# A change to a kernel

A Trainium2 kernel in raw Bass for eight cores. Each change is traced through the code before it is run; then its result is given, and at the end why.

## The inputs

From the reference program:

~~~python
kernel_name = 'mk_seq_postln_d1_jaxref_1024_f1c22a'
~~~

The reference program's inputs, by name, type and shape, before any split over the cores:

~~~text
L0_attn_src: float32 [2, 8192, 1024]
L0_attn_ln1_g: float32 [1024]
L0_attn_ln1_b: float32 [1024]
L0_attn_ln2_g: float32 [1024]
L0_attn_ln2_b: float32 [1024]
L0_attn_W1: float32 [1024, 4096]
L0_attn_b1: float32 [4096]
L0_attn_W2: float32 [4096, 1024]
L0_attn_b2: float32 [1024]
L0_ffn_Wg: float32 [8, 1024]
L0_ffn_bg: float32 [8]
L0_ffn_w1: float32 [8, 2048, 1024]
L0_ffn_w2: float32 [8, 1024, 1024]
~~~

## The kernel

This version passes the check below. Parts that the changes do not touch are left out, as marked.

~~~python
import numpy as np
import ml_dtypes
import concourse.bass as bass
import concourse.mybir as mybir
from concourse.bass_utils import run_bass_kernel_spmd
F32 = mybir.dt.float32
BF16 = mybir.dt.bfloat16
I32 = mybir.dt.int32
U32 = mybir.dt.uint32
AF = mybir.ActivationFunctionType
ALU = mybir.AluOpType
AX = mybir.AxisListType
NCORES = 8
T = 2048
HALO = 256
TH = T + 2 * HALO
D = 1024
DC = 8
H = 16
S = 8192
DFF = 4096
NHC = DFF // 128
NT = T // 128
NKT = TH // 128
# ... lines 25 to 27 left out
LN_EPS = 1e-5
# ... lines 29 to 41 left out
SBUF_END = 229376 - 64
class Ctr:
    def __init__(self, nc, name):
        self.h = nc.alloc_semaphore(name)
        self.n = 0
    def inc(self, instr, k=1):
        instr.then_inc(self.h, k)
        self.n += k
        return (self.h, self.n)
    def now(self):
        return (self.h, self.n)
class Bump:
    def __init__(self, lo, hi):
        self.at, self.hi = lo, hi
    def take(self, nbytes):
        o = (self.at + 31) // 32 * 32
        self.at = o + nbytes
        assert self.at <= self.hi, (self.at, self.hi)
        return o
class Builder:
# ... lines 62 to 64 left out
        self.te, self.ve, self.se, self.sy, self.ge = nc.tensor, nc.vector, nc.scalar, nc.sync, nc.gpsimd
# ... lines 66 to 75 left out
    def wait(self, eng, *toks):
        for tok in toks:
            if tok is None:
                continue
            h, n = tok
            key = (eng.engine, id(h))
            if self.seen.get(key, 0) >= n:
                continue
            self.seen[key] = n
            eng.wait_ge(h, n)
    def dram(self):
        nc = self.nc
        def ext(name, shape, dt=F32):
            return nc.dram_tensor(name, shape, dt, kind="ExternalInput").ap()
        self.d_srcP = ext("srcP", [TH, D])
# ... lines 91 to 104 left out
        self.d_y = nc.dram_tensor("y_d", [T, D], F32, kind="Internal").ap()
        self.d_acc = nc.dram_tensor("acc_d", [T, D], F32, kind="Internal").ap()
        self.d_pw1 = nc.dram_tensor("pw1_d", [len(PRE), 128, DC, MDFF], BF16, kind="Internal").ap()
        self.d_pw2 = nc.dram_tensor("pw2_d", [len(PRE), 128, DC, D], BF16, kind="Internal").ap()
        self.d_xg = nc.dram_tensor("xg_d", [NSLOT, ROW // 2], I32, kind="Internal").ap()
    def sbuf(self):
        nc = self.nc
        def at(name, shape, dt, off):
            return nc.alloc_sbuf_tensor_at(name, shape, dt, offset=off).ap()
# ... lines 114 to 117 left out
        self.IDENT = con("ident_s", [128, 128], BF16)
# ... lines 119 to 126 left out
        self.VONES = con("vones_s", [128, NKT], BF16)
        self.CTALL = con("ctall_s", [128, NT, E], F32)
        self.NEGM = con("negm_s", [128, 1], F32)
        self.MROW = con("mrow_s", [128, 1], F32)
# ... lines 131 to 137 left out
        self.ST = [con(f"st{k}_s", [128, 12], F32) for k in range(4)]
        self.MV = [con(f"mv{k}_s", [128, 2], F32) for k in range(4)]
        self.VE = [con(f"vee{k}_s", [128, 1], F32) for k in range(4)]
        self.RS = [con(f"rs{k}_s", [128, 1], F32) for k in range(4)]
# ... lines 142 to 156 left out
        g["sl"] = con("g_sl", [128, E], F32)
        g["so"] = con("g_so", [128, 2, E], F32)
        g["sf"] = con("g_sf", [128, 2], F32)
# ... lines 160 to 162 left out
        RO = W2O + 65536
        self.W1 = at("w1_s", [128, DC, DFF], BF16, W1O)
        self.W2 = at("w2_s", [128, NHC, D], BF16, W2O)
        nb = Bump(RO, SBUF_END)
        u01 = nb.take(2 * 4096)
        g1o = nb.take(4096)
        b1o = nb.take(4096)
        self.G1 = at("g1_s", [128, D], F32, g1o)
        self.B1 = at("b1_s", [128, D], F32, b1o)
        self.UBF = at("ubf", [128, D], BF16, nb.take(2048))
        RA = nb.at
# ... lines 174 to 203 stand in the diff
        self.XT = [at(f"xt{k}", [128, DC, CAP], BF16, w.take(DC * CAP * 2)) for k in range(2)]
        self.AB = at("ab", [128, DC, CAP], BF16, w.take(DC * CAP * 2))
        c = Bump(RO, SBUF_END)
        self.XGI = [at(f"xgs{k}", [128, CT, ROW // 2], I32, c.take(CT * ROW * 2)) for k in range(2)]
        self.GA = [at(f"ga{k}", [128, D], F32, c.take(4096)) for k in range(8)]
        self.OS = [at(f"os{k}", [128, D], F32, c.take(4096)) for k in range(NOS)]
        self.SG = [at(f"sg{k}", [128, CAP], BF16, x.take(CAP * 2)) for k, x in enumerate((w, c))]
# ... lines 211 to 213 left out
        self.FX = at("fx", [128, 4, D], BF16, f.take(8192))
        self.FY = at("fy", [128, 4, D], F32, f.take(16384))
        self.FXT = at("fxt", [128, DC, 512], BF16, f.take(8192))
        self.FA = at("fa", [128, DC, 512], BF16, f.take(8192))
        self.FSG = at("fsg", [128, 512], BF16, f.take(1024))
        self.FO = at("fo", [128, D], F32, f.take(4096))
        self.PS = nc.alloc_psum_tensor("ps", [128, 8, 512], F32).ap()
        self.PSB = self.PS.bitcast(BF16)
    def sems(self):
        nc = self.nc
# ... lines 224 to 236 stand in the diff
        self.cAC = [Ctr(nc, f"c_ac{k}") for k in range(4)]
        self.cSB = [Ctr(nc, f"c_sb{k}") for k in range(2)]
        self.cXI = Ctr(nc, "c_xi")
        self.cSC = [Ctr(nc, f"c_sc{k}") for k in range(2)]
        self.cE1 = [Ctr(nc, f"c_e1{k}") for k in range(2)]
        self.cE2 = [Ctr(nc, f"c_e2{k}") for k in range(2)]
        self.cD1 = [Ctr(nc, f"c_d1{k}") for k in range(2)]
        self.cD2 = [Ctr(nc, f"c_d2{k}") for k in range(2)]
        self.cXG = [Ctr(nc, f"c_xg{k}") for k in range(2)]
        self.cGA = [Ctr(nc, f"c_ga{k}") for k in range(8)]
        self.cGS = [Ctr(nc, f"c_gs{k}") for k in range(8)]
        self.cOS = [Ctr(nc, f"c_os{k}") for k in range(NOS)]
# ... lines 249 to 254 left out
    def stats(self, k, src):
        ve, sV = self.ve, self.sV
        ve.bn_stats(self.ST[k][:, 0:6], src[:, 0:512])
        self.wait(ve, sV.inc(ve.bn_stats(self.ST[k][:, 6:12], src[:, 512:1024])))
        self.wait(ve, sV.inc(ve.bn_aggr(self.MV[k], self.ST[k])))
        return sV.inc(ve.tensor_scalar_add(self.VE[k], self.MV[k][:, 1:2], LN_EPS))
# ... lines 261 to 290 stand in the diff
            self.w1_tok = self.cW1.inc(self.ge.dma_start(out=self.W1[:, i, :], in_=r[:, i, :]), 16)
# ... lines 292 to 373 stand in the diff
                if (j, hf) == (0, 1):
                    self.wait(te, t_e4)
                mm = te.matmul(PS[:, b0 + col // 512, col % 512:col % 512 + 128],
                               self.SRCB[64 * hf:64 * hf + 64, (i + j) % 7, hp, :],
                               self.SRCB[64 * hf:64 * hf + 64, (i + 2) % 7, hp, :],
                               start=True, stop=True)
                if t_e4 is None:
                    t_e4 = sT.inc(mm)
            t_qk[n] = sT.inc(mm)
        def ex(n):
            b0 = 3 * (n % 2)
            self.wait(se, t_qk[n])
            if n >= 4:
                self.wait(se, t_pv[n - 4])
# ... lines 388 to 410 stand in the diff
            v_mk[n] = sV.inc(ve.tensor_mul(e, e, tri))
        def group(n):
            i, hp = divmod(n, 8)
            return 3 * i + hp // 3
        def pv(n):
            i, hp = divmod(n, 8)
# ... lines 417 to 429 stand in the diff
                c0 = 130 * (hp % 3) + 65 * hf
                for j in range(5):
                    mm = te.matmul(PS[:, bank, c0:c0 + 65],
                                   ES[:, n % 4, 640 * hf + 128 * j:640 * hf + 128 * j + 128],
                                   self.VTOK[:, (i + j) % 7, hp, 65 * hf:65 * hf + 65],
                                   start=(j == 0), stop=(j == 4))
            t_pv[n] = sT.inc(mm)
        def load_consts():
            for out, in_ in ((self.SUT, self.d_sut), (self.B1T, self.d_b1T), (self.MISC, self.d_misc),
                             (self.WG, self.d_wgT.rearrange("(c p) e -> p c e", p=128)),
                             (self.BG, self.d_bg.broadcast_to([128, E]))):
                self.c2_tok = self.cG1.inc(sy.dma_start(out=out, in_=in_), 16)
            self.cG1.inc(sy.dma_start(out=self.G1, in_=self.d_rows[0:1, :].broadcast_to([128, D])), 16)
            self.g1_tok = self.cG1.inc(sy.dma_start(out=self.B1, in_=self.d_rows[1:2, :].broadcast_to([128, D])), 16)
        def evict(n):
            i, hp = divmod(n, 8)
            if hp not in (2, 5, 7):
                return
            g = group(n)
            bank, k = 6 + g % 2, g % 2
            h0 = 6 * (hp // 3)
            nh = 6 if hp != 7 else 4
            base, pairs = PS.offset + 512 * bank, nh // 2
            sums = bass.AP(PS.tensor, base, [[4096, 128], [130, pairs], [129, 2]])
            vals = bass.AP(PS.tensor, base + 1, [[4096, 128], [130, pairs], [64, 2], [1, 64]])
            rd = self.RD[k][:, 0:nh].rearrange("p (c h) -> p c h", h=2)
            self.wait(ve, t_pv[n])
            self.wait(ve, sV.inc(ve.reciprocal(rd, sums)))
# ... lines 458 to 510 stand in the diff
                    self.prep_ut(t, self.vt_tok[NKT - 1], bank=2 - t)
        self.t_attn = t_pv[NU - 1]
        self.s_attn = s_ex[NU - 1]
        self.v_attn = sV.now()
    def load_u(self, t, *free):
        sy = self.sy
        self.wait(sy, self.ys_tok[t], *free)
        self.u_tok[t] = self.cU[t % 4].inc(sy.dma_start(out=self.U[t % 4], in_=self.d_y[128 * t:128 * t + 128, :]), 16)
    def load_sb(self, t, *free):
        sy = self.sy
        self.wait(sy, *free)
        self.sbl_tok[t] = self.cSB[t % 2].inc(
            sy.dma_start(out=self.SB[t % 2], in_=self.d_srcP[HALO + 128 * t:HALO + 128 * t + 128, :]), 16)
    def add_sb(self, t):
# ... lines 525 to 545 stand in the diff
        if bank == 3:
            self.wait(te, self.x_bank3)
        mm = None
        for dc in range(DC):
            mm = te.matmul(self.PSB[:, bank, 128 * dc:128 * dc + 128], src[:, 128 * dc:128 * dc + 128], self.IDENT,
                           is_transpose=True, start=True, stop=True)
        return self.sT.inc(mm)
    def prep_ut(self, t, *free, bank=3):
        se = self.se
        self.t_ut[t] = self.transpose8(self.UBF1 if t == 1 else self.UBF, self.s_ub[t], bank=bank)
        self.wait(se, self.t_ut[t], *free)
        c = 128 * (t % 2)
        self.s_ut[t] = self.sS.inc(
            se.copy(self.UT[:, :, c:c + 128], self.PSB[:, bank, :].rearrange("p (c n) -> p c n", c=DC)))
        if bank == 3:
            self.x_bank3 = self.s_ut[t]
    def post(self, t):
        ve, se, sy, sV = self.ve, self.se, self.sy, self.sV
        k, u = 2 + t % 2, self.U[t % 4]
        b = 4 + 2 * (t % 2)
        self.wait(ve, self.t_f2[t], self.s_ub[t])
        self.v_f2[t] = sV.inc(ve.tensor_add(u, u, self.PS[:, b:b + 2, :].rearrange("p b n -> p (b n)")))
        self.wait(ve, self.v_f2[t])
        p = self.rstd(k, self.stats(k, u))
        self.wait(ve, sV.inc(ve.scalar_tensor_tensor(u, u, self.MV[k][:, 0:1], self.G2, ALU.subtract, ALU.mult)))
        self.wait(ve, p, self.v_sba[t])
        self.v_sb[t] = sV.inc(ve.scalar_tensor_tensor(u, u, self.RS[k], self.SB[t % 2], ALU.mult, ALU.add))
        self.wait(ve, self.v_sb[t])
        p = self.rstd(k, self.stats(k, u))
        self.wait(ve, p)
        self.v_x1[t] = sV.inc(ve.tensor_scalar(u, u, self.MV[k][:, 0:1], self.RS[k], ALU.subtract, ALU.mult))
        self.wait(sy, self.v_x1[t])
        self.ac_tok[t] = self.cAC[t % 4].inc(sy.dma_start(out=self.d_acc[128 * t:128 * t + 128, :], in_=u), 16)
        if t + 2 < NT:
            self.load_sb(t + 2, self.v_sb[t])
    def hi_cast(self, t):
        se = self.se
        self.wait(se, self.v_x1[t], self.sc_tok.get(t - 2), self.xi_tok if t % 2 else None)
        self.s_hi[t] = self.sS.inc(se.copy(self.HI[t % 2][:, 0:D], self.U[t % 4]))
    def low(self, t):
        ve = self.ve
        self.wait(ve, self.s_hi[t], self.t_lo.get(t - 1))
        self.v_lo[t] = self.sV.inc(ve.tensor_sub(self.LO, self.U[t % 4], self.HI[t % 2][:, 0:D]))
    def gate_hi(self, t):
        se = self.se
        tok = self.transpose8(self.HI[t % 2], self.s_hi[t])
        self.wait(se, tok, self.t_glo.get(t - 1))
        self.x_bank3 = self.s_ht[t] = self.sS.inc(
            se.copy(self.HT, self.PSB[:, 3, :].rearrange("p (c n) -> p c n", c=DC)))
    def gate_lo(self, t):
        te, se = self.te, self.se
        self.wait(te, self.s_ht[t], self.v_cum.get(t - 1))
        mm = None
# ... lines 599 to 602 left out
        self.wait(se, tok, t_h)
        self.x_bank3 = self.s_lt[t] = self.sS.inc(
            se.copy(self.HT, self.PSB[:, 3, :].rearrange("p (c n) -> p c n", c=DC)))
    def gate_mm(self, t):
        te, ve, se, sV = self.te, self.ve, self.se, self.sV
        g, PS = self.G, self.PS
        self.wait(te, self.s_lt[t])
        mm = None
# ... lines 611 to 622 left out
        s_ex = self.sS.inc(se.activation(g["ex"], g["df"], AF.Exp))
# ... lines 624 to 627 left out
        sV.inc(ve.tensor_tensor(g["mm"][:, 0:1], g["ixf"][:, 0:1], g["ixf"][:, 1:2], ALU.min))
        w(ve.tensor_tensor(g["mm"][:, 1:2], g["ixf"][:, 0:1], g["ixf"][:, 1:2], ALU.max))
# ... lines 630 to 632 left out
        self.wait(ve, self.sc_tok.get(t - 2), self.xi_tok if t % 2 else self.v_hi0)
        sV.inc(ve.tensor_scalar(hii[:, W_F:W_F + 16].rearrange("p (a e) -> p a e", a=2), g["ohm"],
                                self.MISC[:, 32 + t:33 + t], BIG, ALU.mult, ALU.add))
        sV.inc(ve.tensor_scalar(hii[:, W_T:W_T + 1], self.MISC[:, 32 + t:33 + t], BIG, None, ALU.add))
        self.wait(ve, s_ex)
# ... lines 638 to 640 left out
        w(ve.tensor_mul(g["ow"], g["oh"], g["w"].unsqueeze(2).broadcast_to([128, 2, E])))
# ... lines 642 to 644 left out
    def gate_cnt(self, t):
        te, ve, ge, sV = self.te, self.ve, self.ge, self.sV
        g, PS = self.G, self.PS
# ... lines 648 to 651 left out
        t_c = self.sT.inc(te.matmul(PS[:, 2, 24:32], self.ONESB, g["ind"], start=False, stop=True,
                                    skip_group_check=True))
        self.wait(ve, t_c)
        w(ve.tensor_add(g["sl"], PS[:, 2, 16:24], self.BASEC))
        self.v_cum[t] = sV.inc(ve.tensor_add(self.BASEC, PS[:, 2, 24:32], self.BASEC))
        w(ve.tensor_mul(g["so"], g["oh"], g["sl"].unsqueeze(1).broadcast_to([128, 2, E])))
        w(ve.tensor_reduce(g["sf"], g["so"], AX.X, ALU.add))
        v_si = sV.inc(ve.tensor_copy(self.SI[t % 2], g["sf"]))
# ... lines 660 to 664 left out
    def ffn(self):
        te, ve, se, sy, ge = self.te, self.ve, self.se, self.sy, self.ge
        sT, sV, sS = self.sT, self.sV, self.sS
        self.sbl_tok, self.v_sba, self.t_f2 = {}, {}, {}
        self.v_f2, self.v_sb, self.v_x1, self.ac_tok, self.s_hi, self.v_lo = {}, {}, {}, {}, {}, {}
        self.t_lo, self.s_ht, self.s_lt, self.t_glo, self.v_ind, self.v_cum, self.sc_tok = {}, {}, {}, {}, {}, {}, {}
        self.x_bank3 = self.s_attn
        after_a = (self.t_attn, self.s_attn, self.v_attn)
        last_ys = tuple(self.ys_tok[i] for i in range(NT - 3, NT))
# ... lines 674 to 687 stand in the diff
        sV.inc(ve.memset(self.HII[1][:, 0:W_F], 0))
        v_in = sV.inc(ve.memset(self.HII[1][:, W_F:ROW // 2], int(BIG)))
        self.wait(ve, self.c2_tok)
        ve.tensor_copy(self.BASEC, self.MISC[:, 24:32])
        self.wait(ve, sV.inc(ve.tensor_copy(self.WGC[:, :, 0:E], self.WG)))
        sV.inc(ve.scalar_tensor_tensor(self.WGC[:, :, E:2 * E], self.WGC[:, :, 0:E], -1.0, self.WG,
                                       ALU.mult, ALU.add))
        lo = self.LO[0:3, :]
        self.wait(ve, self.cB2.now())
        for k in range(3):
            self.wait(ve, sV.inc(ve.tensor_copy(lo, self.B2F)))
            m = self.MISC[0:3, 16 + k:17 + k]
            if k == 0:
                sV.inc(ve.tensor_scalar(self.B2R, lo, m, None, ALU.mult))
            else:
                sV.inc(ve.scalar_tensor_tensor(self.B2R, lo, m, self.B2R, ALU.mult, ALU.add))
            self.wait(ve, sV.inc(ve.tensor_sub(self.B2F, self.B2F, lo)))
        v_b2 = sV.now()
        self.load_u(3, v_b2)
        def clear_lists():
            self.wait(se, v_in)
# ... lines 709 to 716 stand in the diff
        for b in range(NB):
            ta, tb = 2 * b, 2 * b + 1
            pa, pb = ta - 2, tb - 2
            na, nb = ta + 2, tb + 2
            more = b + 1 < NB
            self.wait(te, self.s_ut[ta], self.s_ut[tb])
            for hc in range(NHC):
                n = b * NHC + hc
                bank = n % 2
                if n >= 2:
                    self.wait(te, s_h[n - 2])
                mm = None
                for dc in range(DC):
                    mm = te.matmul(self.PS[:, bank, 0:256], self.W1[:, dc, 128 * hc:128 * hc + 128], self.UT[:, dc, :],
                                   start=(dc == 0), stop=(dc == DC - 1))
                t1 = sT.inc(mm)
                self.wait(se, t1)
# ... lines 734 to 740 stand in the diff
                        self.post(pb)
                    if hc == 1:
                        self.gate_hi(pa)
                    if hc == 4:
                        self.gate_lo(pa)
                    if hc == 10:
                        self.gate_mm(pa)
                    if hc == 12:
                        self.hi_cast(pb)
                    if hc == 14:
                        self.gate_cnt(pa)
                        self.low(pb)
                    if hc == 15:
                        self.gate_hi(pb)
                    if hc == 18:
                        self.gate_lo(pb)
                    if hc == 21:
                        self.gate_mm(pb)
                    if hc == 25:
                        self.gate_cnt(pb)
                    if hc == 28:
                        self.add_sb(ta)
                        self.add_sb(tb)
                    if hc == 26:
                        for go in precast[2 * b - 2:2 * b]:
                            go()
                    if more and hc == 2:
                        self.load_u(na, self.ac_tok[pa], self.s_hi[pa], self.v_lo[pa])
# ... lines 769 to 790 stand in the diff
                    if more and k == 0:
                        if hc == 2:
# ... lines 793 to 800 stand in the diff
                            self.prep_ut(nb)
                    if k == 1:
                        if hc == 22:
                            self.hi_cast(ta)
                            self.low(ta)
                        if not more and hc == 25:
                            self.gate_hi(ta)
                        if not more and hc == 28:
                            self.gate_lo(ta)
                self.t_f2[t] = sT.inc(mm)
# ... lines 811 to 821 left out
    def early_expert_loads(self):
        self.e1_tok, self.e2_tok = {}, {}
        for go in self.load_w1e(0, self.t_f1end):
            go()
    def precast_list(self):
        ge = self.ge
        def part(x, w, lo, hi):
            def go():
                src, dst = ((self.d_mw1, self.d_pw1), (self.d_mw2, self.d_pw2))[w]
                self.pw_tok[x] = self.cPW[x].inc(ge.dma_start(
                    out=dst[x][:, lo:hi, :],
                    in_=src[PRE[x]].rearrange("(c p) n -> p c n", p=128)[:, lo:hi, :]), 16)
            return go
# ... lines 835 to 839 left out
    def moe_entry(self):
        nc = self.nc
        te, ve, se, sy, ge = self.te, self.ve, self.se, self.sy, self.ge
        sV = self.sV
        g = self.G
        self.preload_set("silu_and_others")
        self.wait(ve, sV.now())
        self.wait(ve, sV.inc(ve.tensor_sub(g["sl"], self.BASEC, self.MISC[:, 24:32])))
        self.wait(ve, sV.inc(ve.tensor_reduce(g["df"], g["sl"], AX.X, ALU.max)))
        v_fl = sV.inc(ve.tensor_scalar(self.FLAG, g["df"], float(CAP), None, ALU.is_gt))
        for eng in (te, ve, se, sy, ge):
            self.wait(eng, v_fl)
# ... lines 852 to 858 left out
    def load_w1e(self, e, *free):
        if e in PRE:
            self.wait(self.sy, self.pw_tok[PRE.index(e)], *free)
# ... lines 862 to 864 left out
        def part(c):
            def go():
                self.wait(self.ge, *free)
                self.e1_tok[e] = self.cD1[e % 2].inc(self.ge.dma_start(
                    out=self.W1E[e % 2][:, c:c + 2, :],
                    in_=self.d_mw1[e].rearrange("(c p) n -> p c n", p=128)[:, c:c + 2, :]), 16)
            return go
        return [part(c) for c in (0, 2, 4, 6)]
    def load_w2e(self, e, *free):
        if e in PRE:
            self.wait(self.sy, self.pw_tok[PRE.index(e)], *free)
# ... lines 876 to 878 left out
        self.wait(self.ge, *free)
        self.e2_tok[e] = self.cD2[e % 2].inc(self.ge.dma_start(
            out=self.W2E[e % 2], in_=self.d_mw2[e].rearrange("(c p) n -> p c n", p=128)), 16)
    def sparse(self):
        te, ve, se, sy, ge = self.te, self.ve, self.se, self.sy, self.ge
        sT, sV, sS, sP = self.sT, self.sV, self.sS, self.sP
        PS, PSB = self.PS, self.PSB
# ... lines 886 to 889 left out
        def load_xg(e, *free):
            self.wait(sy, *free)
# ... lines 892 to 906 left out
        na = nb = 0
        def transposes(e, t):
# ... lines 909 to 911 left out
            bank = 4 + 2 * r
# ... lines 913 to 922 left out
            xt, src = self.XT[e % 2][:, :, 128 * t:128 * t + 128], PSB[:, bank, :].rearrange("p (c n) -> p c n", c=DC)
# ... lines 924 to 933 left out
        s_sg, v_a = {}, {}
        pend = []
        for e in range(E):
            k = e % 2
            for t in range(CT):
                gi = CT * e + t
                sl = gi % 8
# ... lines 941 to 943 left out
                if gi >= 8:
                    self.wait(ge, gs_tok[gi - 8], v_o.get(gi - 8))
# ... lines 946 to 952 left out
            for j in range(DC):
# ... lines 954 to 972 left out
                if n >= 2:
                    self.wait(se, v_a[n - 2])
# ... lines 975 to 987 left out
            for t in range(CT):
                gi = CT * e + t
                sl = gi % 8
# ... lines 991 to 995 left out
                for f in range(DC):
                    self.wait(te, v_a[DC * e + f])
# ... lines 998 to 1015 left out
                if e > 0:
                    q = gi % 4
                    p_r = self.rstd(q, self.stats(q, ga))
                    def finish(gi=gi, sl=sl, q=q, p_r=p_r, k=k, t=t, e=e):
                        o = gi % NOS
                        self.wait(ve, p_r, os_tok.get(gi - NOS))
# ... lines 1022 to 1039 left out
        for c in self.cOS:
            self.wait(ge, c.now())
        for c in self.cGS:
            self.wait(ge, c.now())
    def dense(self):
        nc = self.nc
        te, ve, se, sy, ge = self.te, self.ve, self.se, self.sy, self.ge
        fT, fV, fS, fP = (Ctr(nc, "f_" + x) for x in "tvsp")
        fD, fO = Ctr(nc, "f_d"), Ctr(nc, "f_o")
        PS, PSB = self.PS, self.PSB
# ... lines 1050 to 1052 left out
        for eng in (te, ve, se, sy, ge):
            self.wait(eng, *end_b)
# ... lines 1055 to 1057 left out
        for c in range(4):
            rows = self.d_acc[512 * c:512 * c + 512, :].rearrange("(t p) n -> p t n", p=128)
            self.wait(ge, t_end, v_end, o_tok)
            fD.inc(ge.dma_start(out=self.FX, in_=rows), 16)
            self.wait(ge, fD.now())
            d_x = fD.inc(ge.dma_start(out=self.FY, in_=rows), 16)
            self.wait(te, d_x)
            for t in range(4):
                if t:
                    self.wait(te, fS.now())
# ... lines 1068 to 1074 left out
            self.wait(te, fS.now())
            for e in range(E):
                self.wait(ge, t_end, v_end, d_x)
                fD.inc(ge.dma_start(out=W1E, in_=self.d_mw1[e].rearrange("(c p) n -> p c n", p=128)), 16)
                self.wait(ge, fD.now())
                d_w = fD.inc(ge.dma_start(out=W2E, in_=self.d_mw2[e].rearrange("(c p) n -> p c n", p=128)), 16)
                self.wait(te, d_w, v_end)
                for j in range(DC):
                    if j:
                        self.wait(te, fV.now())
# ... lines 1085 to 1091 left out
                    if j:
                        self.wait(se, fV.now())
# ... lines 1094 to 1096 left out
                self.wait(te, fV.now())
                for t in range(4):
                    if t:
                        self.wait(te, fV.now())
# ... lines 1101 to 1112 left out
            for t in range(4):
                y = self.FY[:, t, :]
                fV.inc(ve.bn_stats(self.ST[0][:, 0:6], y[:, 0:512]))
                self.wait(ve, fV.inc(ve.bn_stats(self.ST[0][:, 6:12], y[:, 512:1024])))
                self.wait(ve, fV.inc(ve.bn_aggr(self.MV[0], self.ST[0])))
                self.wait(ge, fV.inc(ve.tensor_scalar_add(self.VE[0], self.MV[0][:, 1:2], LN_EPS)))
# ... lines 1119 to 1129 left out
def make_inputs(core, X):
    bf = ml_dtypes.bfloat16
    b, t0 = core // 4, 2048 * (core % 4)
    src = np.asarray(X["L0_attn_src"][b], np.float32)
    pad = np.zeros((TH, D), np.float32)
    lo, hi = max(0, t0 - HALO), min(S, t0 + T + HALO)
# ... lines 1136 to 1164 left out
def kernel(**inputs):
# ... lines 1166 to 1169 left out
    for c in range(NCORES):
        b, t0 = c // 4, 2048 * (c % 4)
        out[b, t0:t0 + T] = np.asarray(res.results[c]["out"])
    return out
~~~

## The check

Each version is built for the chip and then run in the instruction-level simulator with its race detector on. The run must end, and the outputs must be finite and agree with the reference within bounds. A version can fail by a data race, a semaphore race, a deadlock, NaN or inf, wrong values, a read of memory that it has not written, or a refusal by the build. The simulator fills memory that was never written with NaN and refuses most reads of bytes that still belong to an earlier tile. The race detector takes semaphore waits and drains, with what follows from them, as order. Queue order serves between TensorE's matmuls and transposes, except in the row-tile case below; on another engine it does not order a compute instruction's write after an earlier compute instruction's read, whatever the distance. It also counts as data races, when nothing orders them, two engines on one PSUM bank and 32-partition quadrant, reads included; two matmuls from different row tiles of one tiling mode into one bank and quadrant; and two Pool instructions in which different Q7 cores both read or both write the same 16 partitions, the cores being counted from each operand's start partition. A wait on an engine's compute instruction covers its earlier compute instructions. Most reads of SBUF or PSUM bytes last written under another tensor's name are refused, padding included.

## Change 1, to the kernel above

~~~diff
--- before.py
+++ after.py
@@ -174,30 +174,34 @@
         a = Bump(RA, SBUF_END)
         self.SRCB = at("srcb", [128, 7, DC, 128], BF16, a.take(7 * 2048))
         self.VTOK = at("vtok", [128, 7, 8, 130], BF16, a.take(7 * 2080))
-        self.SF = at("sf", [128, 6, D], F32, a.take(6 * 4096))
+        sfo = a.take(7 * 4096)
+        self.SF = at("sf", [128, 7, D], F32, sfo)
         x = Bump(W2O + 49152, W2O + 65536)
         self.ES = at("es", [128, 4, 1280], BF16, x.take(4 * 2560))
         self.TMP = at("tmpa", [128, 2, 384], F32, x.take(2 * 1536))
         self.ONESF = at("onesf_s", [1, 128], F32, x.take(512))
         self.IDENTF = at("identf_s", [128, 128], F32, x.take(512))
         b = Bump(RA, SBUF_END)
-        u23 = b.take(2 * 4096)
-        self.U = [at("u0", [128, D], F32, u01), at("u1", [128, D], F32, u01 + 4096),
-                  at("u2", [128, D], F32, u23), at("u3", [128, D], F32, u23 + 4096)]
         self.HQ = at("hq", [128, NHC, 256], BF16, b.take(16384))
-        self.G2 = at("g2_s", [128, D], F32, b.take(4096))
-        self.B2F = at("b2f_s", [3, D], F32, u23 + 4096)
-        self.B2L = at("b2l_s", [128, D], F32, b.take(4096))
-        self.SB = [at(f"sb{k}", [128, D], F32, b.take(4096)) for k in range(2)]
+        u3 = b.take(4096)
+        self.B2F = at("b2f_s", [3, D], F32, u3)
         self.HII = [at(f"hi{k}", [128, ROW // 2], I32, b.take(ROW * 2)) for k in range(2)]
         self.HI = [x.bitcast(BF16) for x in self.HII]
         self.LO = at("lo", [128, D], BF16, b.take(2048))
-        assert b.at >= RA + 7 * 2048 + 7 * 2080 + 4 * 4096
+        self.G2 = at("g2_s", [128, D], F32, b.take(4096))
+        self.B2L = at("b2l_s", [128, D], F32, b.take(4096))
+        self.SB = [at(f"sb{k}", [128, D], F32, b.take(4096)) for k in range(2)]
+        assert u3 + 4096 + 2 * 2176 + 2048 <= sfo and b.at <= sfo + 4 * 4096
+        b.at = sfo + 4 * 4096
         self.UT = at("ut", [128, DC, 256], BF16, b.take(4096))
+        u2 = b.take(4096)
+        self.U = [at("u0", [128, D], F32, u01), at("u1", [128, D], F32, u01 + 4096),
+                  at("u2", [128, D], F32, u2), at("u3", [128, D], F32, u3)]
         hto = b.take(2048)
         self.HT = at("ht", [128, DC, 128], BF16, hto)
         self.UBF1 = at("ubf1", [128, D], BF16, hto)
         self.B2R = at("b2r_s", [3, D], BF16, b.take(2048))
+        assert b.at == sfo + 7 * 4096
         self.W1E = [at(f"w1e{k}", [128, DC, MDFF], BF16, W1O + 32768 * k) for k in range(2)]
         self.W2E = [at(f"w2e{k}", [128, DC, D], BF16, W2O + 16384 * k) for k in range(2)]
         w = Bump(W2O + 32768, W2O + 65536)
@@ -224,13 +228,13 @@
         self.sT, self.sV, self.sS, self.sP = (Ctr(nc, "s_" + x) for x in "tvsp")
         self.cC = Ctr(nc, "c_const")
         self.cI = Ctr(nc, "c_ident")
-        self.cFa, self.cFb = Ctr(nc, "c_fa"), Ctr(nc, "c_fb")
+        self.cF = [Ctr(nc, f"c_f{k}") for k in range(3)]
         self.cB2 = Ctr(nc, "c_b2")
         self.cPW = [Ctr(nc, f"c_pw{k}") for k in range(len(PRE))]
-        self.cSF = [Ctr(nc, f"c_sf{k}") for k in range(6)]
+        self.cSF = [Ctr(nc, f"c_sf{k}") for k in range(7)]
         self.cYS = [Ctr(nc, f"c_ys{k}") for k in range(3)]
         self.cW1 = Ctr(nc, "c_w1")
-        self.cW2 = Ctr(nc, "c_w2")
+        self.cW2 = [Ctr(nc, f"c_w2{k}") for k in range(3)]
         self.cG1 = Ctr(nc, "c_g1")
         self.cG2 = Ctr(nc, "c_g2")
         self.cU = [Ctr(nc, f"c_u{k}") for k in range(4)]
@@ -261,30 +265,32 @@
     def rstd(self, k, v_ve):
         self.wait(self.ge, v_ve)
         return self.sP.inc(self.ge.tensor_tensor(self.RS[k], self.VE[k], self.MH, ALU.pow))
-    def key_blocks(self, kt, hp, n, bank, col):
+    def key_blocks(self, kts, hp, n, bank, col):
         mm = None
-        for j in range(n):
-            mm = self.te.matmul(self.PSB[:, bank, col + 128 * j:col + 128 * j + 128],
-                                self.VTOK[:, kt % 7, hp + j, 1:129], self.IDENT,
-                                is_transpose=True, start=True, stop=True)
+        for x, kt in enumerate(kts):
+            for j in range(n):
+                c = col + 128 * (n * x + j)
+                mm = self.te.matmul(self.PSB[:, bank, c:c + 128], self.VTOK[:, kt % 7, hp + j, 1:129], self.IDENT,
+                                    is_transpose=True, start=True, stop=True)
         return self.sT.inc(mm)
-    def key_copy(self, eng, ctr, kt, hp, n, bank, col, *toks):
+    def key_copy(self, eng, ctr, kts, hp, n, bank, col, *toks):
         self.wait(eng, *toks)
-        dst = self.SRCB[:, kt % 7, hp:hp + n, :]
-        src = self.PSB[:, bank, col:col + 128 * n].rearrange("p (c k) -> p c k", c=n)
+        k = len(kts)
+        dst = self.SRCB[:, kts[0] % 7:kts[0] % 7 + k, hp:hp + n, :]
+        src = self.PSB[:, bank, col:col + 128 * n * k].rearrange("p (k c n) -> p k c n", k=k, c=n)
         return ctr.inc(eng.tensor_copy(dst, src) if eng is self.ve else eng.copy(dst, src))
     def load_sf(self, kt, *free):
         sy = self.sy
         self.wait(sy, *free)
-        self.sf_tok[kt] = self.cSF[kt % 6].inc(
-            sy.dma_start(out=self.SF[:, (kt + 4) % 6], in_=self.d_srcP[128 * kt:128 * kt + 128, :]), 16)
+        self.sf_tok[kt] = self.cSF[kt % 7].inc(
+            sy.dma_start(out=self.SF[:, kt % 7], in_=self.d_srcP[128 * kt:128 * kt + 128, :]), 16)
     def build_v(self, kt, *free):
         ge, sl = self.ge, kt % 7
         self.wait(ge, *free)
         self.wait(ge, self.sf_tok[kt], self.v_const)
         ge.tensor_copy(self.VTOK[:, sl, :, 0:130:129], self.VONES[:, kt:kt + 1].unsqueeze(1).broadcast_to([128, 8, 2]))
         self.vt_tok[kt] = self.sP.inc(ge.tensor_copy(
-            self.VTOK[:, sl, :, 1:129], self.SF[:, (kt + 4) % 6].rearrange("p (c n) -> p c n", c=8)))
+            self.VTOK[:, sl, :, 1:129], self.SF[:, kt % 7].rearrange("p (c n) -> p c n", c=8)))
     def load_w(self, i):
         if i < 8:
             r = self.d_w1.rearrange("(c p) n -> p c n", p=128)
@@ -292,82 +298,100 @@
         else:
             j = 4 * (i - 8)
             r = self.d_w2.rearrange("(c p) n -> p c n", p=128)
-            self.w2_tok = self.cW2.inc(self.ge.dma_start(out=self.W2[:, j:j + 4, :], in_=r[:, j:j + 4, :]), 16)
+            g = max(0, i - 13)
+            self.w2_tok[g] = self.cW2[g].inc(self.ge.dma_start(out=self.W2[:, j:j + 4, :], in_=r[:, j:j + 4, :]), 16)
     def prologue(self):
         te, ve, se, sy, ge = self.te, self.ve, self.se, self.sy, self.ge
-        self.k_tok, self.sf_tok, self.vt_tok = {}, {}, {}
+        self.k_tok, self.sf_tok, self.vt_tok, self.w2_tok = {}, {}, {}, {}
+        rows = self.d_srcP[0:640, :].rearrange("(k p) n -> p k n", p=128)
+        PARTS = ((0, 2), (2, 4), (4, 8))
+        def load_part(x):
+            lo, hi = (128 * h for h in PARTS[x])
+            return self.cF[x].inc(sy.dma_start(out=self.SF[:, 0:5, lo:hi], in_=rows[:, :, lo:hi]), 16)
+        d_f = [load_part(0)]
         v_ident = self.cI.inc(sy.dma_start(out=self.IDENT, in_=self.d_ident), 16)
+        d_f.append(load_part(1))
         self.cC.inc(sy.dma_start(out=self.VONES, in_=self.d_vones), 16)
         self.v_const = self.cC.inc(sy.dma_start(out=self.TRI, in_=self.d_tri), 16)
-        rows = self.d_srcP[0:640, :].rearrange("(k p) n -> p k n", p=128)
-        for c, lo in ((self.cFa, 0), (self.cFb, 512)):
-            c.inc(sy.dma_start(out=self.SF[:, 4:6, lo:lo + 512], in_=rows[:, 0:2, lo:lo + 512]), 16)
-            c.inc(sy.dma_start(out=self.SF[:, 0:3, lo:lo + 512], in_=rows[:, 2:5, lo:lo + 512]), 16)
+        d_f.append(load_part(2))
         for kt in range(5):
-            self.sf_tok[kt] = self.cFb.now()
-        self.load_sf(5)
-        self.wait(ge, self.v_const)
-        for kt in range(5):
-            ge.tensor_copy(self.VTOK[:, kt, :, 0:130:129], self.VONES[:, kt:kt + 1].unsqueeze(1).broadcast_to([128, 8, 2]))
-        for half, c in ((0, self.cFa), (1, self.cFb)):
-            self.wait(ge, c.now())
-            for kt in range(5):
-                tok = self.sP.inc(ge.tensor_copy(
-                    self.VTOK[:, kt, 4 * half:4 * half + 4, 1:129],
-                    self.SF[:, (kt + 4) % 6, 512 * half:512 * half + 512].rearrange("p (c n) -> p c n", c=4)))
-                if half:
-                    self.vt_tok[kt] = tok
-            if half == 0:
-                self.va_tok = tok
-        for kt in (6, 7):
-            self.load_sf(kt, self.vt_tok[kt - 6])
+            self.sf_tok[kt] = d_f[2]
+        for kt in (5, 6):
+            self.load_sf(kt)
+        def cast(eng, ctr, x, k0, k1):
+            h0, h1 = PARTS[x]
+            self.wait(eng, d_f[x])
+            return ctr.inc(eng.tensor_copy(
+                self.VTOK[:, k0:k1, h0:h1, 1:129],
+                self.SF[:, k0:k1, 128 * h0:128 * h1].rearrange("p k (c n) -> p k c n", n=128)))
         ve.memset(self.ONESF, 1.0)
         ve.memset(self.ONESB, 1.0)
         ve.memset(self.MH, -0.5)
         ve.memzero(self.CZ)
         ve.memset(self.CO, 1.0)
+        v_a = cast(ve, self.sV, 0, 0, 3)
+        p_a = cast(ge, self.sP, 0, 3, 5)
         self.wait(ve, v_ident)
         v_id = self.sV.inc(ve.tensor_copy(self.IDENTF, self.IDENT))
         self.preload_set("exp_and_others")
-        self.wait(te, self.va_tok, v_ident)
-        t_k = [self.key_blocks(kt, 0, 4, kt, 0) for kt in range(5)]
-        self.k_half = [self.key_copy(*((ve, self.sV) if kt % 2 else (se, self.sS)), kt, 0, 4, kt, 0, t_k[kt])
-                       for kt in range(5)]
-        self.wait(te, *self.k_half)
-        t = self.sT.inc(te.matmul(self.PS[:, 0, :], self.SRCB[0:64, 2, 0, :], self.SRCB[0:64, 0:4, 0, :],
+        p_b = cast(ge, self.sP, 1, 0, 5)
+        self.wait(ge, self.v_const)
+        p_one = self.sP.inc(ge.tensor_copy(self.VTOK[:, 0:5, :, 0:130:129],
+                                           self.VONES[:, 0:5].unsqueeze(2).unsqueeze(3).broadcast_to([128, 5, 8, 2])))
+        self.va_tok = (v_a, p_one)
+        for kt in range(5):
+            self.vt_tok[kt] = cast(ge, self.sP, 2, kt, kt + 1)
+        for kt in (7, 8):
+            self.load_sf(kt, v_a, self.vt_tok[kt - 7])
+        self.build_v(5)
+        self.wait(te, v_a, v_ident)
+        t0 = self.key_blocks((0, 1, 2), 0, 2, 0, 0)
+        self.wait(te, p_a)
+        t1 = self.key_blocks((3, 4), 0, 2, 1, 0)
+        k_a = (self.key_copy(se, self.sS, (0, 1, 2), 0, 2, 0, 0, t0), self.key_copy(ve, self.sV, (3, 4), 0, 2, 1, 0, t1))
+        self.wait(te, *k_a)
+        t = self.sT.inc(te.matmul(self.PS[:, 5, :], self.SRCB[0:64, 2, 0, :], self.SRCB[0:64, 0:4, 0, :],
                                   start=True, stop=True))
+        self.wait(te, p_b)
+        t0 = self.key_blocks((0, 1, 2), 2, 2, 6, 0)
+        t1 = self.key_blocks((3, 4), 2, 2, 7, 0)
         self.wait(ve, t)
-        v = self.sV.inc(ve.tensor_reduce(self.MROW, self.PS[:, 0, :], AX.X, ALU.max))
-        self.wait(te, v, v_id)
-        t = self.sT.inc(te.matmul(self.PS[0:1, 1, 0:128], self.MROW, self.IDENTF, is_transpose=True,
-                                  start=True, stop=True))
-        self.wait(ve, t)
-        v = self.sV.inc(ve.tensor_reduce(self.MROW[0:1, :], self.PS[0:1, 1, 0:128], AX.X, ALU.max))
-        self.wait(te, v)
-        t = self.sT.inc(te.matmul(self.PS[:, 1, 0:1], self.ONESF, self.MROW[0:1, :], start=True, stop=True))
-        self.wait(ve, t)
-        self.v_negm = self.sV.inc(ve.tensor_scalar(self.NEGM, self.PS[:, 1, 0:1], -1.0, 24.0, ALU.mult, ALU.add))
+        v_m = self.sV.inc(ve.tensor_reduce(self.MROW, self.PS[:, 5, :], AX.X, ALU.max))
+        self.k_b = (self.key_copy(se, self.sS, (0, 1, 2), 2, 2, 6, 0, t0),
+                    self.key_copy(ve, self.sV, (3, 4), 2, 2, 7, 0, t1))
+        def offset():
+            self.wait(te, v_m, v_id)
+            t = self.sT.inc(te.matmul(self.PS[0:1, 5, 0:128], self.MROW, self.IDENTF, is_transpose=True,
+                                      start=True, stop=True))
+            self.wait(ve, t)
+            v = self.sV.inc(ve.tensor_reduce(self.MROW[0:1, :], self.PS[0:1, 5, 0:128], AX.X, ALU.max))
+            self.wait(te, v)
+            t = self.sT.inc(te.matmul(self.PS[:, 5, 0:1], self.ONESF, self.MROW[0:1, :], start=True, stop=True))
+            self.wait(ve, t)
+            return self.sV.inc(ve.tensor_scalar(self.NEGM, self.PS[:, 5, 0:1], -1.0, 24.0, ALU.mult, ALU.add))
+        self.offset = offset
     def attention(self):
         te, ve, se, sy, ge = self.te, self.ve, self.se, self.sy, self.ge
-        sT, sV, sS = self.sT, self.sV, self.sS
-        PS, PSB, ES = self.PS, self.PSB, self.ES
+        sT, sV, sS, sP = self.sT, self.sV, self.sS, self.sP
+        PS, ES = self.PS, self.ES
         NU = NT * 8
         t_qk, t_pv, s_ex, v_mk, v_ev, t_kb, v_kc = {}, {}, {}, {}, {}, {}, {}
-        self.wait(se, self.v_negm)
         self.wait(ve, self.v_const)
-        self.wait(te, self.v_negm)
         tri = self.TRI.unsqueeze(1).broadcast_to([128, 2, 2, 128])
         def qk(n):
             i, hp = divmod(n, 8)
             b0 = 3 * (n % 2)
-            if i > 0 or hp == 4:
-                self.wait(te, *(self.k_tok[i + j] for j in range(5)))
+            if i == 0 and hp in (2, 4):
+                self.wait(te, *(self.k_b if hp == 2 else self.k_c))
+            if i > 0:
+                self.wait(te, self.k_tok[i + 4, hp])
             if n >= 2:
                 self.wait(te, s_ex[n - 2], v_kc.get(n - 2))
             kt = i + 5
-            if kt < NKT and 3 <= hp < 7:
+            nk = (0 if hp < 4 else 2) if i == 0 else 1
+            if kt < NKT and nk:
                 self.wait(te, self.vt_tok[kt])
-                t_kb[n] = self.key_blocks(kt, 2 * (hp - 3), 2, b0 + 1, 256)
+                t_kb[n] = nk, self.key_blocks((kt,), 2 * hp - 8 if i == 0 else hp, nk, b0 + 1, 256)
             mm = t_e4 = None
             for j, hf in ((4, 0), (1, 1), (0, 0), (2, 1), (1, 0), (3, 1), (2, 0), (4, 1), (3, 0), (0, 1)):
                 col = 896 * hf + 128 * j
@@ -388,23 +412,19 @@
             src = bass.AP(PS.tensor, PS.offset + 512 * b0, [[4096, 128], [896, 2], [1, 640]])
             s_ex[n] = sS.inc(se.activation(ES[:, n % 4, :].rearrange("p (h k) -> p h k", h=2), src, AF.Exp,
                                            bias=self.NEGM))
-        def second_halves():
-            self.wait(te, self.vt_tok[4])
-            for kts, bank, eng, ctr in (((0, 1), 7, se, sS), ((2, 3), 6, ve, sV), ((4,), 7, se, sS)):
-                if kts == (4,):
-                    self.wait(te, self.k_tok[0])
-                t = [self.key_blocks(kt, 4, 4, bank, 512 * (kt % 2)) for kt in kts][-1]
-                self.wait(eng, t)
-                dst = self.SRCB[:, kts[0]:kts[0] + len(kts), 4:8, :]
-                src = PSB[:, bank, 0:512 * len(kts)].rearrange("p (k c n) -> p k c n", k=len(kts), c=4)
-                tok = ctr.inc(eng.tensor_copy(dst, src) if eng is ve else eng.copy(dst, src))
-                for kt in kts:
-                    self.k_tok[kt] = tok
+        def second_half(x):
+            kts = ((0, 1), (2, 3), (4,))[x]
+            self.wait(te, self.vt_tok[4], *(self.k_b if x == 0 else self.k_c))
+            t = self.key_blocks(kts, 4, 4, 7, 0)
+            self.k_c = (self.key_copy(ve, sV, kts, 4, 4, 7, 0, t),)
         def key_part(n):
             if n in t_kb:
                 i, hp = divmod(n, 8)
-                v_kc[n] = self.key_copy(ve, sV, i + 5, 2 * (hp - 3), 2, 3 * (n % 2) + 1, 256, t_kb[n], s_ex[n])
-                self.k_tok[i + 5] = v_kc[n]
+                nk, tok = t_kb[n]
+                h0 = 2 * hp - 8 if i == 0 else hp
+                v_kc[n] = self.key_copy(ve, sV, (i + 5,), h0, nk, 3 * (n % 2) + 1, 256, tok, s_ex[n])
+                for h in range(h0, h0 + nk):
+                    self.k_tok[i + 5, h] = v_kc[n]
         def mask(n):
             self.wait(ve, s_ex[n])
             e = bass.AP(ES.tensor, ES.offset + (n % 4) * 1280, [[5120, 128], [640, 2], [512, 2], [1, 128]])
@@ -417,13 +437,13 @@
             g = group(n)
             bank = 6 + g % 2
             if i == 0 and hp == 0:
-                self.wait(te, self.va_tok)
+                self.wait(te, *self.va_tok, *self.k_b)
             if i > 0 or hp == 4:
-                self.wait(te, *(self.vt_tok[i + j] for j in range(5)))
+                self.wait(te, self.vt_tok[i + 4])
             if hp % 3 == 0 and g >= 2:
                 self.wait(te, v_ev[g - 2])
-            if i == 0:
-                self.wait(te, self.k_tok[3], self.k_tok[4] if g == 1 else None)
+            if g == 1:
+                self.wait(te, *self.k_c)
             self.wait(te, v_mk[n])
             mm = None
             for hf in range(2):
@@ -458,53 +478,57 @@
             tmp = self.TMP[:, k, 0:64 * nh].rearrange("p (c h d) -> p c h d", h=2, d=64)
             v_ev[g] = sV.inc(ve.tensor_mul(tmp, vals, rd.unsqueeze(3).broadcast_to([128, pairs, 2, 64])))
             self.wait(ve, v_ev[g], self.sf_tok[i + 2], self.vt_tok[i + 2])
-            y = self.SF[:, i % 6, 64 * h0:64 * (h0 + nh)]
+            y = self.SF[:, (i + 2) % 7, 64 * h0:64 * (h0 + nh)]
             v = sV.inc(ve.tensor_add(y, y, self.TMP[:, k, 0:64 * nh]))
             if hp == 7:
                 self.wait(sy, v)
                 self.ys_tok[i] = self.cYS[i % 3].inc(
-                    sy.dma_start(out=self.d_y[128 * i:128 * i + 128, :], in_=self.SF[:, i % 6]), 16)
+                    sy.dma_start(out=self.d_y[128 * i:128 * i + 128, :], in_=self.SF[:, (i + 2) % 7]), 16)
                 if i == 0:
                     load_consts()
-                if i >= 1 and i + 7 < NKT:
-                    self.load_sf(i + 7, self.ys_tok[i - 1])
+                if i >= 1 and i + 8 < NKT:
+                    self.load_sf(i + 8, self.ys_tok[i - 1])
                 if i in (3, 4):
                     self.load_u(i - 3)
+                if i == 13:
+                    self.load_u(2, self.vt_tok[NKT - 1])
         self.ys_tok = {}
         self.u_tok, self.p_r1, self.v_u, self.s_ub, self.t_ut, self.s_ut = {}, {}, {}, {}, {}, {}
         self.x_bank3 = None
-        for n in range(NU + 4):
+        prep = {}
+        for t in (0, 1):
+            for x, go in enumerate(self.prep_steps(t)):
+                prep[NU - 44 + 16 * t + 3 * x] = go
+        for n in range(NU + 3):
+            if n in (2, 3, 4):
+                second_half(n - 2)
             if n < NU:
-                qk(n)
+                if n != 1:
+                    qk(n)
+                if n == 0:
+                    v_negm = self.offset()
+                    self.wait(te, v_negm)
+                    self.wait(se, v_negm)
+                    qk(1)
                 ex(n)
-            if n == 1:
-                second_halves()
             if 0 <= n - 1 < NU:
                 key_part(n - 1)
                 mask(n - 1)
             if 0 <= n - 2 < NU:
                 pv(n - 2)
-            if 0 <= n - 4 < NU:
-                evict(n - 4)
-            if n % 8 == 0 and n < NU and n // 8 + 5 < NKT:
+            if 0 <= n - 3 < NU:
+                evict(n - 3)
+            if n in prep:
+                prep[n]()
+            if n % 8 == 2 and n < NU and n // 8 + 6 < NKT:
                 i = n // 8
-                self.build_v(i + 5, t_pv[8 * (i - 1) - 1] if i >= 2 else None)
-            if n % 8 == 3 and n < NU:
-                i = n // 8
-                if i < 12:
-                    self.load_w(i)
-                elif i >= 14:
-                    self.load_w(i - 2)
-            if n == NU - 24:
-                self.prep_stats(0)
-                self.prep_affine(0)
-            if n == NU - 16:
-                self.prep_stats(1)
-                self.prep_affine(1)
-            if n == NU - 8:
-                self.prep_cast(0)
+                self.build_v(i + 6, t_pv[8 * i - 1] if i >= 1 else None)
+            if n % 8 == 3 and n // 8 < 14:
+                self.load_w(n // 8)
+            if n == NU - 10:
+                self.prep_cast(0, ge, sP)
             if n == NU - 4:
-                self.prep_cast(1)
+                self.prep_cast(1, ge, sP, self.ys_tok[11])
             if n == NU:
                 self.wait(te, s_ex[NU - 2])
                 for t in (0, 1):
@@ -525,21 +549,31 @@
         ve = self.ve
         self.wait(ve, self.sbl_tok[t], self.g2_tok)
         self.v_sba[t] = self.sV.inc(ve.tensor_add(self.SB[t % 2], self.SB[t % 2], self.B2L))
-    def prep_stats(self, t):
-        self.wait(self.ve, self.u_tok[t])
-        k = t % 2
-        self.p_r1[t] = self.rstd(k, self.stats(k, self.U[t % 4]))
-    def prep_affine(self, t):
-        ve, se, ge, sV = self.ve, self.se, self.ge, self.sV
+    def prep_steps(self, t):
+        ve, sV = self.ve, self.sV
         k, u = t % 2, self.U[t % 4]
-        self.wait(ve, self.g1_tok)
-        self.wait(ve, sV.inc(ve.scalar_tensor_tensor(u, u, self.MV[k][:, 0:1], self.G1, ALU.subtract, ALU.mult)))
-        self.wait(ve, self.p_r1[t])
-        self.v_u[t] = sV.inc(ve.scalar_tensor_tensor(u, u, self.RS[k], self.B1, ALU.mult, ALU.add))
-    def prep_cast(self, t):
-        se = self.se
-        self.wait(se, self.v_u[t], self.t_ut.get(t - 1), self.vt_tok[NKT - 1])
-        self.s_ub[t] = self.sS.inc(se.copy(self.UBF1 if t == 1 else self.UBF, self.U[t % 4]))
+        def half(x):
+            self.wait(ve, self.u_tok[t])
+            self.v_bs = sV.inc(ve.bn_stats(self.ST[k][:, 6 * x:6 * x + 6], u[:, 512 * x:512 * x + 512]))
+        def moments():
+            self.wait(ve, self.v_bs)
+            self.wait(ve, sV.inc(ve.bn_aggr(self.MV[k], self.ST[k])))
+            self.p_r1[t] = self.rstd(k, sV.inc(ve.tensor_scalar_add(self.VE[k], self.MV[k][:, 1:2], LN_EPS)))
+        def centre():
+            self.wait(ve, self.g1_tok)
+            self.v_c1 = sV.inc(ve.scalar_tensor_tensor(u, u, self.MV[k][:, 0:1], self.G1, ALU.subtract, ALU.mult))
+        def scale():
+            self.wait(ve, self.v_c1, self.p_r1[t])
+            self.v_u[t] = sV.inc(ve.scalar_tensor_tensor(u, u, self.RS[k], self.B1, ALU.mult, ALU.add))
+        return [lambda: half(0), lambda: half(1), moments, centre, scale]
+    def prep(self, t):
+        for go in self.prep_steps(t):
+            go()
+    def prep_cast(self, t, eng=None, ctr=None, *free):
+        eng, ctr = eng or self.se, ctr or self.sS
+        self.wait(eng, self.v_u[t], self.t_ut.get(t - 1), self.vt_tok[NKT - 1], *free)
+        dst, src = self.UBF1 if t == 1 else self.UBF, self.U[t % 4]
+        self.s_ub[t] = ctr.inc(eng.copy(dst, src) if eng is self.se else eng.tensor_copy(dst, src))
     def transpose8(self, src, *toks, bank=3):
         te = self.te
         self.wait(te, *toks)
@@ -674,14 +708,15 @@
         self.wait(se, self.t_attn, self.c2_tok)
         self.wait(ge, *after_a)
         for e in (ve, sy):
-            self.wait(e, *after_a, *last_ys)
+            self.wait(e, *after_a)
         self.load_w(14)
         self.load_w(15)
         self.cB2.inc(sy.dma_start(out=self.B2F, in_=self.d_rows[4:5, :].broadcast_to([3, D])), 16)
+        for e in (ve, sy):
+            self.wait(e, *last_ys)
+        self.load_sb(0)
         for o, r in ((self.G2, 2), (self.B2L, 3)):
             self.g2_tok = self.cG2.inc(sy.dma_start(out=o, in_=self.d_rows[r:r + 1, :].broadcast_to([128, D])), 16)
-        self.load_u(2)
-        self.load_sb(0)
         self.load_sb(1)
         sV.inc(ve.memset(self.HII[0], 0))
         self.v_hi0 = sV.now()
@@ -709,8 +744,6 @@
             self.xi_tok = self.cXI.inc(se.dma_start(
                 out=self.d_xg.rearrange("(t p) c -> p t c", p=128),
                 in_=self.HII[1].unsqueeze(1).broadcast_to([128, NSLOT // 128, ROW // 2])), 16)
-        self.add_sb(0)
-        self.add_sb(1)
         self.wait(te, self.w1_tok)
         precast = self.precast_list()
         s_h = {}
@@ -734,7 +767,7 @@
                 s_h[n] = sS.inc(se.activation(self.HQ[:, hc, :], self.PS[:, bank, 0:256], AF.Relu,
                                               bias=self.B1T[:, hc:hc + 1]))
                 self.t_f1end = t1
-                if b == 0 and hc == 8:
+                if b == 0 and hc == 26:
                     clear_lists()
                 if b > 0:
                     if hc == 0:
@@ -769,22 +802,24 @@
                     if more and hc == 15:
                         self.load_u(nb, self.ac_tok[pb], self.s_hi[pb], self.v_lo[pb])
                 if more and hc == 22:
-                    self.prep_stats(na)
-                    self.prep_affine(na)
-            self.wait(te, self.w2_tok, v_b2, self.v_attn)
+                    self.prep(na)
+            self.wait(te, self.w2_tok[0], v_b2, self.v_attn)
             if not more:
                 self.early_expert_loads()
             for k, t in enumerate((ta, tb)):
                 if t >= 2:
                     self.wait(te, self.v_f2[t - 2])
                 if k == 1:
+                    if b == 0:
+                        self.add_sb(0)
+                        self.add_sb(1)
                     self.post(ta)
                 for hf in range(2):
                     te.matmul(self.PS[:, 4 + 2 * k + hf, :], self.ONESB[0:3, :], self.B2R[:, 512 * hf:512 * hf + 512],
                               start=True, stop=False)
                 mm = None
                 for hc in range(NHC):
-                    self.wait(te, s_h[b * NHC + hc])
+                    self.wait(te, s_h[b * NHC + hc], self.w2_tok[max(0, hc // 4 - 5)])
                     for hf in range(2):
                         mm = te.matmul(self.PS[:, 4 + 2 * k + hf, :], self.HQ[:, hc, 128 * k:128 * k + 128],
                                        self.W2[:, hc, 512 * hf:512 * hf + 512], start=False, stop=(hc == NHC - 1))
@@ -793,8 +828,7 @@
                             self.prep_cast(na)
                         if hc == 8:
                             self.prep_ut(na, self.t_f1end)
-                            self.prep_stats(nb)
-                            self.prep_affine(nb)
+                            self.prep(nb)
                         if hc == 20:
                             self.prep_cast(nb)
                         if hc == 27:
~~~

### Trace

1. The diff, hunk by hunk.
- Memory: SF grows from 6 to 7 slots, based at `sfo`. The phase-B layout `b` is re-ordered: HQ first, u3/B2F, HII, LO, G2, B2L, SB, UT, u2, HT/UBF1, B2R.
- Semaphores: `cF[3]`, `cSF[7]` and `cW2[3]` replace their predecessors.
- `key_blocks`/`key_copy` take tuples of key tiles. `load_sf` and `build_v` use slot `kt % 7`.
- `load_w` splits `w2_tok` into groups.
- Prologue: loads by head parts, casts on VectorE and Pool, banks 0, 1, 5, 6, 7, with `offset` deferred.
- Attention: `k_tok[kt, hp]`, `second_half(x)` on bank 7, evict lag 3, `build_v(i+6)`, y in slot `(i+2) % 7`.
- Preparation: `prep_steps`, with casts on Pool.
- ffn: waits reordered, `add_sb` moved, `load_u(2)` moved into attention, per-group W2 waits.

2. Space. Relative to RA: SRCB 14336, VTOK 14560, so `sfo` = RA+28896 (32-aligned if RA is) and SF ends at RA+57568. In `b`: HQ ends at 16384 and u3 at 20480. The assert takes HII as at most 2176 bytes each, so HII and LO stay below `sfo`: 20480+4352+2048 = 26880 ≤ 28896. G2, B2L and SB are 16384 bytes, ending near 43264 against `sfo`+16384 = 45280. After `b.at = sfo + 4*4096`, UT takes SF slot 4, u2 slot 5, HT/UBF1 plus B2R slot 6. The total is `sfo`+28672, which meets the last assert. The old SF used six slots and the old `b` ended elsewhere; SBUF_END cannot be checked without the omitted offsets beyond `Bump`'s own assert.

3. Which phase-A bytes do early phase-B writes hit? U2 is SF slot 5. `load_u(2, self.vt_tok[NKT-1])` is issued at evict i=13. NKT = 2560/128 = 20. Slot 5 holds kt 5, 12, 19. Token i uses kt i+2: kt 19 is never a query tile, so its last reader is `build_v(19)`, covered by `vt_tok[19]`. Tile 12 is y for i=10, stored before `load_sf(19)`. That load is issued at i=11 with `ys_tok[10]`. `build_v(19)` is issued at n%8==2 with i=13, n=106; evict of i=13 hp 7 is n=111+3=114. The token exists.
`load_u` also waits `ys_tok[2]`. U2 closes.

4. UBF1 and UBF. UBF1 sits in slot 6: kt 6, 13; kt 13 is y for i=11, stored under `ys_tok[11]`. `prep_cast(1, ge, sP, self.ys_tok[11])` at n=124 waits for it; i=11 evicts at n=98. Next user of slot 6 would be kt 20, absent. UBF lies before RA, outside SF. U0 and U1 are also outside (u01 at RO). The casts also wait `vt_tok[19]`. The steps: prep at 84,87,90,93,96 and 100,103,106,109,112. `load_u(0)` is issued at evict i=3 (n=34), so `u_tok` exists. `v_u[0]` exists at n=96 and the cast is at n=118. `t_ut.get(0)` at n=124 is None, and UBF1 is separate from UBF.

5. UT in slot 4: kt 4, 11, 18. kt 11 is y for i=9; kt 18 is loaded at i=10 after `ys_tok[9]`, and is the query tile? i+2=18 needs i=16, absent. Its reader is `build_v(18)`, earlier on Pool than `vt_tok[19]`. `prep_ut` at n=128 writes UT after its transpose, which waits `s_ub`, itself after `vt_tok[19]`, and the ScalarE wait lists `vt_tok[NKT-1]`. UT closes.

6. SF reload in the loop. `load_sf(i+8, ys_tok[i-1])`: slot (i+8)%7 = (i+1)%7 is the slot of token i-1. For i=1, kt 9 into slot 2, which held kt 2 and y 0. Its V casts on Pool precede the add through `vt_tok[2]`. kt 7 and 8 go to slots 0 and 1, waiting `v_a` and `vt_tok[0]`, `vt_tok[1]`. Slots 0 and 1 are read by `v_a` (VectorE heads 0,1), `p_b` and part 2 on Pool; all are covered. Tokens `i+8<20` reach kt 19 at i=11. kt 3..6 as query tiles: the add waits `sf_tok[5]` and `vt_tok[5]`. Fine.

7. Is V for tile 0..4 complete for its readers? VectorE writes heads 0-1 of tiles 0-2 (`v_a`), Pool the rest. `vt_tok[kt]` is a Pool token and does not cover `v_a`. `evict` i=0 adds into slot 2, which VectorE itself read in `v_a`; `key_copy` on VectorE and long waits follow, and PE waited `v_a`, whose product reaches VectorE through `t_pv`. PV at i=0 waits `va_tok` = (`v_a`, `p_one`); `p_one` follows `p_a` and `p_b` on Pool, and a wait covers earlier instructions. PV reading heads 4.. at hp=4 waits `vt_tok[4]`, last of the part-2 casts. hp is the pair index 0..7 of 128 columns, so parts (0,2),(2,4),(4,8) match `h0:h1`.

8. `build_v(5)` writes VTOK slot 5 fresh. `build_v(i+6)` at n=8i+2: i=0 gives kt 6, slot 6. i=1, n=10, kt 7, slot 0, waiting `t_pv[7]`. At n=10 `pv(8)` has just been issued, so the token exists. Who else reads VTOK slot 0? Key transposes of tile 0, earlier on TensorE than `t_pv[7]`. For i=2, kt 8 slot 1: `t_pv[15]`, last reader i=1. Closes.

9. SRCB slot reuse, per head. In block i≥1, `key_blocks((i+5,), hp, 1)` transposes head hp during qk(n), and the copy in `key_part(n)` fills slot (i+5)%7 head hp. Slot (i+5)%7 = (i-2)%7, last read at block i-2; the copy waits `s_ex[n]` and `t_kb[n]`, issued after those matmuls on TensorE. Block i reads tiles i..i+4 and waits `k_tok[i+4, hp]`. In block 0, hp 4..7 fill heads 2hp-8 and +1: 0..7 of tile 5. Block 1 hp 0 (n=8) waits `k_tok[5,0]`, written by `key_part(4)`, issued at n=5. hp 7 needs `key_part(7)`, issued at n=8 before qk(15). `vt_tok[5]` exists at qk(4), and `vt_tok[6]` from n=2 serves block 1. At i=2, n=16 needs `vt_tok[7]`, from n=10.

10. Is the transposed block within the bank safe? Column 256 in bf16 of bank b0+1 is fp32 column 128..255 for nk=2, or 128..191 for nk=1. QK covers columns 0..639 and 896..1535: bank b0+1 holds 0..127 and 384..511. No overlap. qk(n+2) waits `v_kc[n]`, and the VectorE copy waits `s_ex[n]`, after the Exp read. `v_kc[n]` is issued at n+1. Two engines on the bank are thus ordered.

11. Prologue banks. t0 in bank 0: 3×2 blocks = 768 bf16 columns, within 1024. t1 bank 1. Bank 5 holds the estimate; `k_a` precedes. `k_a` is a ScalarE and a VectorE copy of distinct banks. Next bank 6 and 7 copies are `k_b`. qk(0) uses banks 0-2 after TensorE waited `k_a`; heads 0 of tiles 0..4 are in `k_a`. qk(0) is issued before `offset()`, which uses bank 5 after `v_m`; qk(1) uses banks 3-5 after `v_negm`. The [1,128] transpose write after `v_m` and the broadcast matmul after `v` are ordered.
qk(1) at hp=1 needs head 1: present. ex(0) waits `v_negm`.

12. The first trips run: n=0: qk(0), offset, qk(1), ex(0). n=1: qk skipped, ex(1), key_part, mask(0). n=2: `second_half(0)` waits `vt_tok[4]`, `k_b`, writes bank 7, copies on VectorE; then qk(2) waits `k_b`, `s_ex[0]`. pv(0) uses bank 6 after `k_b`. n=3, 4: `second_half(1)`, `(2)`, each waiting the last `k_c`. qk(4) at n=4 waits `k_c` after all three. g=1 begins at pv(3), issued at n=5, bank 7, waiting `k_c`. Group order agrees. evict(2), n=5, reads bank 6; g=2 (pv 6) waits `v_ev[0]`, issued at n=5; pv(6) at n=8. pv(8), g=3, waits `v_ev[1]` from evict(5), n=8. Closes.

13. Are operands legal? `VONES[:, 0:5].unsqueeze(2).unsqueeze(3).broadcast_to([128,5,8,2])` with `VTOK[:, 0:5, :, 0:130:129]` is 3 free dims. `key_copy`'s dst `[128,k,n,128]` likewise. For `p_a`/`v_a`, VectorE reading tiles 0-2 and Pool 3-5 write disjoint bytes.
The Pool writes in `build_v` and casts are in the same partitions per core. `prep_cast` on Pool reads U in SBUF, which is legal.

14. ffn. VectorE and SP wait `after_a`, then B2F is loaded into u3 inside old VTOK, after `t_attn`. Is Pool's reading/writing of VTOK finished there? `vt_tok[19]` precedes via PV. SF slots 0-3 hold G2, B2L, SB after `last_ys` (13,14,15); earlier ys tokens were waited by loads except `ys_tok[11]` and `ys_tok[12]`. Slots: y 11 slot 6, y 12 slot 0, y 13 slot 1, 14 slot 2, 15 slot 3. G2 begins near `sfo`-2016+... at 26880 and reaches into slot 0. `cYS[i%3]`: y 12 and y 15 share `cYS[0]`, so `ys_tok[15]` covers y 12. HII and LO lie wholly in VTOK space.

15. HQ lies over SRCB's 14336 bytes and VTOK's first 2048. The first relu into HQ follows `t1`, TensorE after all PV. ScalarE waits `t_attn`. VectorE's SRCB copies finished before QK read them. B2R sits in slot 6 upper half; VectorE writes it after `last_ys`, and `ys_tok[11]`: `cYS[2]` is shared with y 14, covered.

16. W2 groups: i=8..13 give g=0, hc 0..23; i=14 g=1, hc 24..27; i=15 g=2. `max(0, hc//4-5)` gives hc 24 → 1, 28 → 2. W2 at W2O+49152 is ES/TMP, hc 24 upward, written only by loads 14, 15 after Pool waited `after_a`. Evict's adds reading TMP are in `v_attn`. `load_w` i=0..13 runs at n//8 < 14. Closes.

17. `add_sb` for b=0 now precedes `post(0)`, which needs `v_sba[0]`; `sbl_tok` and `g2_tok` exist. `load_u(3, v_b2)` and `load_u(2)` serve `prep(2)` at hc 22. `clear_lists` at hc 26 of b=0 still precedes `hi_cast(1)`, which needs `xi_tok`. `ta` cast at k=1 hc 22 is tile 0 and uses no `xi_tok`.

18. Weighing. The riskiest access is Pool's UBF1 write over SF slot 6 while y rows 11 are being stored; `self.prep_cast(1, ge, sP, self.ys_tok[11])` closes it. Next is UT and U2 over slots 4 and 5, closed by `vt_tok[NKT - 1]`. No printed line leaves an access unordered, so a pass is forecast, with some residue from the omitted lines and the many moved buffers.

Verdict before the run: it passes the check (chance of passing: 71 in 100).

### Result

The version passed the check. It also gave the right result on a Trainium2 chip.

## Why change 1 passed

A near version failed with a data race:

~~~text
RaceCondition: Single-core race (core 0)
WRITE(sf_108) without proper synchronization with prior op READ(sf_108) which is DVE instruction #6, but this WRITE is only synchronized with DVE instructions through #0. The current op is SDMA packets on HWDGE queue of SP (qSPDynamicHW) engines 0,1,2,3,4,5,6,7,8,9,10,11,12,13,14,15 (#8 on engine 0).
Prior Instruction I-174 : DVE TensorCopy out=[dt.bfloat16@vtok_107_set+1:[[7280, 128], [1040, 3], [130, 2], [1, 128]]] in=[dt.float32@sf_108_set:[[7168, 128], [1024, 3], [1, 256]]]  update:S[s_v]++1
[cut]
~~~

From that version to this one:

~~~diff
--- before.py
+++ after.py
@@ -343,5 +343,5 @@
             self.vt_tok[kt] = cast(ge, self.sP, 2, kt, kt + 1)
         for kt in (7, 8):
-            self.load_sf(kt, self.vt_tok[kt - 7])
+            self.load_sf(kt, v_a, self.vt_tok[kt - 7])
         self.build_v(5)
         self.wait(te, v_a, v_ident)
~~~

The tight place is the prologue's reload of SF slots 0 and 1. `v_a = cast(ve, self.sV, 0, 0, 3)` makes VectorE read the first 256 columns of tiles 0 to 2, while Pool casts the rest. `load_sf(7)` and `load_sf(8)` then overwrite slots 0 and 1 from the SP queue. `vt_tok[0]` and `vt_tok[1]` are Pool tokens, and no Pool instruction before them waits for `v_a`, so they say nothing about that VectorE read.

The line `self.load_sf(kt, v_a, self.vt_tok[kt - 7])` names both readers. The near version lacked `v_a`. Its message reports the DVE TensorCopy whose input is `[[7168, 128], [1024, 3], [1, 256]]`, three tiles of 256 columns, against an SP DMA write of `sf` synchronised with DVE only through #0. The load is likely that of tile 7 into slot 0; the message does not name the tile.

The rule comes from the code and the message: a reload must be ordered after the reads of every engine that reads the slot, in this kernel by a token from each or by one that already follows the others. In the kernel before the change Pool made every cast of the five tiles, so `vt_tok[kt - 6]` alone covered tiles 0 and 1, which stood in slots 4 and 5 there. Slot 2 needs no `v_a`: `load_sf(9)` waits for `ys_tok[0]`, whose store follows a later VectorE add.

The trace in hindsight. The forecast was right. Step 6 decided it: it gave slots 0 and 1 both readers, VectorE through `v_a` and Pool, and quoted the wait on each. Some statements are false. Step 13, "VectorE reading tiles 0-2 and Pool 3-5": the call `cast(ge, self.sP, 0, 3, 5)` covers tiles 3 and 4. Step 17, "`load_u(3, v_b2)` and `load_u(2)` serve `prep(2)`": `load_u(3)` serves `prep(3)`, called as `self.prep(nb)` at hc 8. Step 6 also names `sf_tok[5]` and `vt_tok[5]` for kt 3 to 6, but the add waits for `sf_tok[i + 2]` and `vt_tok[i + 2]`, so those names hold for tile 5 alone. None of these changes the finding. Step 2 left open whether SF's seventh slot fits below SBUF_END, since offsets are omitted; the passing build settles that for this version.

To carry over. When a cast that reads a staging buffer is split between engines, list for each slot every engine that reads it and check that the DMA reusing the slot waits for a token from each, unless one token already follows the other.
